# A change to a kernel

A Trainium2 kernel in raw Bass. Each change is traced through the code before it is run; then its result is given, and at the end why.

## The reference

~~~python
import numpy as np
import jax
import jax.numpy as jnp
def _softmax(x, axis=-1):
    return jax.nn.softmax(x, axis=axis)
def _gelu(x):
    return jax.nn.gelu(x, approximate=True)
def _silu(x):
    return jax.nn.silu(x)
def _sigmoid(x):
    return jax.nn.sigmoid(x)
def _layernorm(x, axis=-1, eps=1e-05):
    m = jnp.mean(x, axis=axis, keepdims=True)
    v = jnp.var(x, axis=axis, keepdims=True)
    return (x - m) / jnp.sqrt(v + eps)
def _scatter_add(tgt, idx, src, axis=0):
    return tgt.at[idx].add(src)
def _segment_sum(src, seg, n):
    return jax.ops.segment_sum(src, seg, n)
kernel_name = 'mk_sandwich_d1_jaxref_r8_dda21e'
def setup_inputs(seed: int=0):
    np.random.seed(seed)
    _w = jnp.asarray
    def _L0_attn_setup():
        import jax, jax.numpy as jnp
        import numpy as np
        B, S, D, H = (4, 256, 128, 16)
        HEAD = D // H
        DENOM = float(np.sqrt(D))
        def _split_heads(x):
            b, s, _ = x.shape
            return x.reshape(b, s, H, HEAD).transpose(0, 2, 1, 3)
        key = jax.random.key(seed)
        ks = jax.random.split(key, 5)
        scale = 1.0 / np.sqrt(D)
        return {'hidden_state': jax.random.normal(ks[0], (B, S, D), dtype=jnp.float32), 'attention_mask': jnp.ones((B, S), dtype=jnp.int32), 'w_q': jax.random.normal(ks[1], (D, D), dtype=jnp.float32) * scale, 'w_k': jax.random.normal(ks[2], (D, D), dtype=jnp.float32) * scale, 'w_v': jax.random.normal(ks[3], (D, D), dtype=jnp.float32) * scale, 'w_o': jax.random.normal(ks[4], (D, D), dtype=jnp.float32) * scale}
    _L0_attn_in = _L0_attn_setup()
    def _L0_ffn_setup():
        import jax, jax.numpy as jnp
        import numpy as np
        HIDDEN = 128
        INTER = 512
        NUM_EXPERTS = 8
        TOP_K = 2
        EPS = 1e-05
        def _layer_norm(x, g, b):
            m = jnp.mean(x, axis=-1, keepdims=True)
            v = jnp.mean(jnp.square(x - m), axis=-1, keepdims=True)
            return (x - m) * jax.lax.rsqrt(v + EPS) * g + b
        key = jax.random.key(seed)
        ks = jax.random.split(key, 8)
        s = 0.02
        return {'x': jax.random.normal(ks[0], (4, 256, HIDDEN), dtype=jnp.float32), 'ln1_g': jnp.ones((HIDDEN,), jnp.float32), 'ln1_b': jnp.zeros((HIDDEN,), jnp.float32), 'attn_w': jax.random.normal(ks[1], (HIDDEN, HIDDEN), jnp.float32) * s, 'ln2_g': jnp.ones((HIDDEN,), jnp.float32), 'ln2_b': jnp.zeros((HIDDEN,), jnp.float32), 'gate_w': jax.random.normal(ks[2], (NUM_EXPERTS, HIDDEN), jnp.float32) * s, 'gate_proj': jax.random.normal(ks[3], (NUM_EXPERTS, INTER, HIDDEN), jnp.float32) * s, 'up_proj': jax.random.normal(ks[4], (NUM_EXPERTS, INTER, HIDDEN), jnp.float32) * s, 'down_proj': jax.random.normal(ks[5], (NUM_EXPERTS, HIDDEN, INTER), jnp.float32) * s}
    _L0_ffn_in = _L0_ffn_setup()
    _d = {'L0_attn_hidden_state': _L0_attn_in['hidden_state'], 'L0_attn_attention_mask': _L0_attn_in['attention_mask'], 'L0_attn_w_q': _L0_attn_in['w_q'], 'L0_attn_w_k': _L0_attn_in['w_k'], 'L0_attn_w_v': _L0_attn_in['w_v'], 'L0_attn_w_o': _L0_attn_in['w_o'], 'L0_ffn_ln1_g': _L0_ffn_in['ln1_g'], 'L0_ffn_ln1_b': _L0_ffn_in['ln1_b'], 'L0_ffn_attn_w': _L0_ffn_in['attn_w'], 'L0_ffn_ln2_g': _L0_ffn_in['ln2_g'], 'L0_ffn_ln2_b': _L0_ffn_in['ln2_b'], 'L0_ffn_gate_w': _L0_ffn_in['gate_w'], 'L0_ffn_gate_proj': _L0_ffn_in['gate_proj'], 'L0_ffn_up_proj': _L0_ffn_in['up_proj'], 'L0_ffn_down_proj': _L0_ffn_in['down_proj']}
    _x0 = _d['L0_attn_hidden_state']
    _d['L0_attn_hidden_state'] = jax.random.normal(jax.random.fold_in(jax.random.key(seed), 1), (8, 256, 128), dtype=_x0.dtype)
    del _x0
    return _d
def reference(L0_attn_hidden_state, L0_attn_attention_mask, L0_attn_w_q, L0_attn_w_k, L0_attn_w_v, L0_attn_w_o, L0_ffn_ln1_g, L0_ffn_ln1_b, L0_ffn_attn_w, L0_ffn_ln2_g, L0_ffn_ln2_b, L0_ffn_gate_w, L0_ffn_gate_proj, L0_ffn_up_proj, L0_ffn_down_proj):
    def _L0_attn_ref(hidden_state, attention_mask, w_q, w_k, w_v, w_o):
        import jax, jax.numpy as jnp
        import numpy as np
        B, S, D, H = (4, 256, 128, 16)
        HEAD = D // H
        DENOM = float(np.sqrt(D))
        def _split_heads(x):
            b, s, _ = x.shape
            return x.reshape(b, s, H, HEAD).transpose(0, 2, 1, 3)
        q = _split_heads(hidden_state @ w_q.T)
        k = _split_heads(hidden_state @ w_k.T)
        v = _split_heads(hidden_state @ w_v.T)
        qk = jnp.einsum('bhqd,bhkd->bhqk', q, k) / DENOM
        attn = jax.nn.softmax(qk, axis=-1)
        ctx = jnp.einsum('bhqk,bhkd->bhqd', attn, v)
        ctx = ctx.transpose(0, 2, 1, 3).reshape(hidden_state.shape[0], hidden_state.shape[1], D)
        return ctx @ w_o.T
    def _L0_ffn_ref(x, ln1_g, ln1_b, attn_w, ln2_g, ln2_b, gate_w, gate_proj, up_proj, down_proj):
        import jax, jax.numpy as jnp
        import numpy as np
        HIDDEN = 128
        INTER = 512
        NUM_EXPERTS = 8
        TOP_K = 2
        EPS = 1e-05
        def _layer_norm(x, g, b):
            m = jnp.mean(x, axis=-1, keepdims=True)
            v = jnp.mean(jnp.square(x - m), axis=-1, keepdims=True)
            return (x - m) * jax.lax.rsqrt(v + EPS) * g + b
        B, S, H = x.shape
        h = x + jnp.einsum('bsh,oh->bso', _layer_norm(x, ln1_g, ln1_b), attn_w)
        t = _layer_norm(h, ln2_g, ln2_b).reshape(-1, H)
        T = t.shape[0]
        logits = jnp.einsum('th,eh->te', t, gate_w)
        top_vals, top_idx = jax.lax.top_k(logits, TOP_K)
        rw = jax.nn.softmax(top_vals, axis=-1)
        comb = jnp.zeros((T, NUM_EXPERTS), dtype=t.dtype)
        comb = comb.at[jnp.arange(T)[:, None], top_idx].add(rw)
        out = jnp.zeros_like(t)
        for e in range(NUM_EXPERTS):
            g = jnp.einsum('th,ih->ti', t, gate_proj[e])
            u = jnp.einsum('th,ih->ti', t, up_proj[e])
            oe = jnp.einsum('ti,hi->th', jax.nn.silu(g) * u, down_proj[e])
            out = out + comb[:, e:e + 1] * oe
        return h + out.reshape(B, S, H)
    x = L0_attn_hidden_state
    x = x + _layernorm(_L0_attn_ref(_layernorm(x, axis=-1), L0_attn_attention_mask, L0_attn_w_q, L0_attn_w_k, L0_attn_w_v, L0_attn_w_o), axis=-1)
    x = x + _layernorm(_L0_ffn_ref(_layernorm(x, axis=-1), L0_ffn_ln1_g, L0_ffn_ln1_b, L0_ffn_attn_w, L0_ffn_ln2_g, L0_ffn_ln2_b, L0_ffn_gate_w, L0_ffn_gate_proj, L0_ffn_up_proj, L0_ffn_down_proj), axis=-1)
    return x
_drawn_inputs = setup_inputs
def setup_inputs(seed=0):
    import zlib
    import numpy as np
    out = dict(_drawn_inputs(seed))
    spreads = {'L0_ffn_ln1_g': (1.0, 0.6),
     'L0_ffn_ln1_b': (0.0, 0.8),
     'L0_ffn_ln2_g': (1.0, 0.6),
     'L0_ffn_ln2_b': (0.0, 0.8)}
    factors = {'L0_ffn_gate_w': 8.0,
     'L0_ffn_gate_proj': 8.0,
     'L0_ffn_up_proj': 8.0,
     'L0_ffn_down_proj': 8.0}
    for name, (base, spread) in spreads.items():
        noise = np.random.default_rng([zlib.crc32(name.encode()), seed]).standard_normal(out[name].shape)
        drawn = base * np.exp(spread * noise) if base else spread * noise
        out[name] = jnp.asarray(drawn.astype(out[name].dtype))
    for name, factor in factors.items():
        out[name] = (out[name] * factor).astype(out[name].dtype)
    return out
~~~

## The kernel

This version passes the check below. Parts that the changes do not touch are left out, as marked.

~~~python
from contextlib import ExitStack
import concourse.bass as bass
from concourse import mybir
P = 128
F32 = mybir.dt.float32
BF16 = mybir.dt.bfloat16
U32 = mybir.dt.uint32
I32 = mybir.dt.int32
ALU = mybir.AluOpType
ACT = mybir.ActivationFunctionType
AX = mybir.AxisListType
# ... lines 12 to 17 stand in the diff
EXPERTS = 8
TOP = 2
LAG = 2
RING = 4
ROW = 132
C_IDENT, C_UPPER, C_ONES, C_IOTA, C_REGION, C_DEST = 0, 128, 256, 384, 400, 416
C_LOWER, C_STEP, C_TILE, C_PAD, C_SHARE, C_END = 424, 488, 504, 544, 676, 684
class Batch:
    def __init__(self, n, parity, pair):
        self.n, self.parity, self.pair = n, parity, pair
    def plus(self, d):
        p = self.parity + d
        return Batch(self.n + d, p % 2, self.pair + p // 2)
def fixed(n):
    return Batch(n, n % 2, n // 2)
class Tile:
    def __init__(self, n, slot, round_):
        self.n, self.slot, self.parity, self.round = n, slot, slot % 2, round_
    def plus(self, d):
        s = self.slot + d
        return Tile(self.n + d, s % RING, self.round + s // RING)
def fixed_tile(n):
    return Tile(n, n % RING, n // RING)
def block_kernel(nc, x, wqk, wv, wo, attn_w, gate_w, norms, gate_up, down, consts, out):
    NB, S, D = x.shape
    QT = S // P
    NT = NB * QT
    TOKENS = NB * S
    INTER = down.shape[1] // EXPERTS
# ... lines 47 to 50 left out
    SCALE = 1.0 / float(D) ** 0.5
# ... lines 52 to 56 left out
    ys = nc.dram_tensor("routed_results", [TOP * TOKENS, D], F32, kind="Internal").ap()
    ctx = ExitStack()
    with ctx:
        def sb(name, shape, dt=F32):
            return ctx.enter_context(nc.sbuf_tensor(name, shape, dt))
        def bank(name):
            return ctx.enter_context(nc.psum_tensor(name, [P, 512], F32))
        def sem(name):
            return ctx.enter_context(nc.semaphore(name))
# ... lines 66 to 72 left out
        neg_half = sb("neg_half", [P, NT])
# ... lines 74 to 84 left out
        x2_sb = sb("x2_sb", [P, NT, D])
        h_sb = sb("h_sb", [P, NT, D])
# ... lines 87 to 95 left out
        stacks = sb("stacks", [P, 2, 2, HEADS, S], BF16)
        q_stack, k_stack = stacks[:, 0], stacks[:, 1]
# ... lines 98 to 134 left out
        before = sb("before", [P, 2, EXPERTS], BF16)
# ... lines 136 to 139 left out
        slot = sb("slot", [P, 2, TOP * QT], U32)
        gate_up_sb = sb("gate_up_sb", [P, EXPERTS * 2 * INTER])
        down_sb = sb("down_sb", [P, EXPERTS * INTER])
# ... lines 143 to 156 left out
        rows_in = sb("rows_in", [P, RING, ROW])
# ... lines 158 to 160 left out
        hidT = sb("hidT", [P, 2, INTER])
        dest = sb("dest", [P, RING], U32)
        weight = sb("weight", [P, RING])
        res = sb("res", [P, RING, D])
        room = stacks[:, :, :, :, :].rearrange("p w a h s -> p (w a h s)").bitcast(F32)
# ... lines 166 to 177 stand in the diff
        s_cst, s_wqk, s_wvo, s_wffn = sem("consts_in"), sem("wqk_in"), sem("small_weights_in"), sem("ffn_weights_in")
        s_xin = [sem("x_in_0"), sem("x_in_1"), sem("x_in_rest")]
        s_const_b, s_stack_ones, s_vzero, s_rows0 = sem("bf16_consts"), sem("stack_ones"), sem("v_ones"), sem("rows_cleared")
        s_xst, s_xmv, s_xve, s_xr = sem("x_stats"), sem("x_mean_var"), sem("x_var_eps"), sem("x_rstd")
        s_half = sem("exponents_ready")
        s_xnb, s_xnow, s_ynb, s_znb, s_hnb = sem("x_bias"), sem("x_scales_at_hand"), sem("y_bias"), sem("z_bias"), sem("h_bias")
        s_xn, s_xnT_ps, s_xnT = sem("x_normed"), sem("xT_in_psum"), sem("xT_in_sbuf")
        s_qk_ps, s_hi, s_rest, s_mid, s_lo = sem("qk_in_psum"), sem("high_part"), sem("rest_after_high"), sem("middle_part"), sem("low_part")
        s_parts = [sem("parts_in_dram_0"), sem("parts_in_dram_1")]
        s_stack = [[sem(f"stack_in_{p}{f}") for f in range(2)] for p in range(2)]
        s_v_ps, s_v = sem("v_in_psum"), sem("v_in_sbuf")
        s_smax_ps, s_smax = sem("max_scores_in_psum"), sem("max_found")
        s_sh_hi, s_sh, s_shT_ps, s_shT = sem("shift_high"), sem("shift_low"), sem("shiftT_in_psum"), sem("shiftT_in_sbuf")
        s_shin = [sem("shift_rows_in_0"), sem("shift_rows_in_1")]
        s_sexp_ps, s_exp, s_pv = sem("exp_scores_in_psum"), sem("probs_ready"), sem("pv_group_done")
        s_u = sem("pv_bank_copied")
        s_uT, s_den, s_ctx = sem("ctx_tile_in_psum"), sem("denominators_inverted"), sem("ctx_tile_ready")
        s_ctxT_ps, s_ctxT, s_y_ps, s_y = sem("ctxT_in_psum"), sem("ctxT_in_sbuf"), sem("y_in_psum"), sem("y_in_sbuf")
        s_yst, s_ymv, s_yve, s_yr, s_yn, s_x2 = sem("y_stats"), sem("y_mean_var"), sem("y_var_eps"), sem("y_rstd"), sem("y_normed"), sem("x2_ready")
        s_zst, s_zmv, s_zve, s_zr, s_z, s_zn = sem("x2_stats"), sem("x2_mean_var"), sem("x2_var_eps"), sem("x2_rstd"), sem("z_ready"), sem("z_normed")
        s_znT_ps, s_znT, s_aw_ps, s_h = sem("znT_in_psum"), sem("znT_in_sbuf"), sem("attn_w_in_psum"), sem("h_ready")
        s_hst, s_hmv, s_hve, s_hr, s_hn = sem("h_stats"), sem("h_mean_var"), sem("h_var_eps"), sem("h_rstd"), sem("h_normed")
        s_tT_ps, s_tT, s_lg_ps, s_lg = sem("tT_in_psum"), sem("tT_in_sbuf"), sem("logits_in_psum"), sem("logits_in_sbuf")
        s_top, s_idx, s_oh, s_chb, s_inb, s_bef = sem("top_values"), sem("top_indices"), sem("one_hots"), sem("chosen_bf16"), sem("batch_counted"), sem("counts_before")
        s_gap, s_gape, s_gaps, s_w0, s_w1 = sem("logit_gap"), sem("gap_exp"), sem("gap_sum"), sem("weight_0"), sem("weight_1")
        s_pl_ps, s_pl, s_slot = sem("places_in_psum"), sem("chosen_places_in_sbuf"), sem("slots_ready")
        s_hn2, s_dst = sem("rows_copied"), sem("destinations_written")
        s_scat = [sem("rows_scattered_0"), sem("rows_scattered_1")]
        s_cnt_ps, s_tab = sem("counts_in_psum"), sem("table_step")
        s_pad = sem("padding_written")
        s_rin = [sem(f"rows_in_{i}") for i in range(RING)]
        s_wn, s_rT_ps, s_rT = sem("expert_weights_placed"), sem("rowsT_in_psum"), sem("rowsT_in_sbuf")
# ... lines 210 to 222 stand in the diff
            return SCATTER * (b.pair + 1) + 16 * b.parity
        def wait(eng, s, value, own=False):
            if not isinstance(value, int) or value > 0:
                eng.wait_ge(s, value)
                if own and not isinstance(value, int):
                    eng.nop(nofuse=True)
        def pipeline(eng, step):
            step(fixed(-1), a=True, m=True, e=False, c=False, d=False, first=True)
            step(fixed(0), a=True, m=True, e=True, c=False, d=False)
            step(fixed(1), a=True, m=True, e=True, c=True, d=False)
            with eng.Fori(0, (NB - 4) // 2) as i:
                step(Batch(i * 2 + 2, 0, i + 1), a=True, m=True, e=True, c=True, d=True)
                step(Batch(i * 2 + 3, 1, i + 1), a=True, m=True, e=True, c=True, d=True)
            step(fixed(NB - 2), a=False, m=True, e=True, c=True, d=True)
            step(fixed(NB - 1), a=False, m=False, e=True, c=True, d=True)
            step(fixed(NB), a=False, m=False, e=False, c=True, d=True)
            step(fixed(NB + 1), a=False, m=False, e=False, c=False, d=True)
        def max_turn(s, m, e, h):
            if h < LAG:
                return (s, HEADS - LAG + h) if e else None
            return (s.plus(1), h - LAG) if m else None
        def tiles(eng, body):
            for n in range(RING):
                body(fixed_tile(n), first=n == 0)
            with eng.Fori(1, TILES // RING - 1) as i:
                for slot in range(RING):
# ... lines 249 to 258 stand in the diff
        def _(sp):
            sp.dma_start(x_sb[:, 0:QT, :], x[0].rearrange("(t p) d -> p t d", p=P)).then_inc(s_xin[0], 16)
            sp.dma_start(cst[:, :], consts).then_inc(s_cst, 16)
            sp.dma_start(wqk_sb[:, :, :], wqk).then_inc(s_wqk, 16)
            sp.dma_start(x_sb[:, QT:2 * QT, :], x[1].rearrange("(t p) d -> p t d", p=P)).then_inc(s_xin[1], 16)
            sp.dma_start(wv_sb[:, :], wv).then_inc(s_wvo, 16)
            sp.dma_start(wo_sb[:, :], wo).then_inc(s_wvo, 16)
            sp.dma_start(attn_w_sb[:, :], attn_w).then_inc(s_wvo, 16)
            sp.dma_start(gate_w_sb[:, :], gate_w).then_inc(s_wvo, 16)
            sp.dma_start(norms_sb[:, :], norms).then_inc(s_wvo, 16)
            sp.dma_start(x_sb[:, 2 * QT:NT, :], x[2:NB].rearrange("b (t p) d -> p (b t) d", p=P)).then_inc(s_xin[2], 16)
            def send_parts(b):
                wait(sp, s_lo, b.n + 1, own=True)
                for f in range(2):
                    sp.dma_start(parts_dram[b.parity, f].rearrange("w i c t -> c (w i) t"),
                                 parts[64 * f:64 * f + 64, b.parity].rearrange("c w i t -> c (w i) t")).then_inc(s_parts[f], 16)
            def stack(b, f, between=lambda: None):
                wait(sp, s_parts[f], 16 * (b.n + 1), own=True)
                wait(sp, s_sexp_ps, (b.n - 2) * HEADS + HD * f + HD, own=True)
                k_parts = parts_dram[b.parity, f, 1].rearrange("i (d s) t -> (i d) (s t)", s=HD)
                sp.dma_start(k_stack[0:STACK, b.parity, HD * f:HD * f + HD, :],
                             k_parts.unsqueeze(0).to_broadcast([PARTS, PARTS * HD, HD * S])).then_inc(s_stack[b.parity][f], 16)
                for i in range(PARTS):
# ... lines 282 to 284 left out
                    sp.dma_start(q_stack[24 * i:24 * i + 24, b.parity, HD * f:HD * f + HD, :],
                                 q_part.unsqueeze(0).to_broadcast([PARTS, HD, HD * S])).then_inc(s_stack[b.parity][f], 16)
            def shift_rows(b, f):
                wait(sp, s_shT, 2 * b.n + f + 1, own=True)
                sp.dma_start(q_stack[STACK:STACK + SHIFT_ROWS, b.parity, HD * f:HD * f + HD, :], shiftT[:, f, :]
                             ).then_inc(s_shin[f], 16)
            def step(s, a, m, e, c, d, first=False):
                if first:
                    for b in (s.plus(1), s.plus(2)):
# ... lines 294 to 304 stand in the diff
                elif m:
# ... lines 306 to 313 stand in the diff
                row = sp.value_load(pad_at[0:1, e_:e_ + 1], min_val=0, max_val=EXPERTS * REGION - P)
                sp.dma_start(xs[bass.ds(row, P), :], cst[:, C_PAD:C_PAD + ROW]).then_inc(s_pad, 16)
            sp.wait_ge(s_pad, 16 * EXPERTS)
            for p in range(2):
                sp.wait_ge(s_scat[p], scattered(fixed(NB - 2 + p)))
            def load_rows(t, first=False, last=False):
                row = sp.value_load(table[0:1, 0, at(t.n)], min_val=0, max_val=EXPERTS * REGION)
                wait(sp, s_rT_ps, t.n - RING + 1, own=True)
                wait(sp, s_aux, t.n - RING + 1, own=True)
                sp.dma_start(rows_in[:, t.slot, :], xs[bass.ds(row, P), :]).then_inc(s_rin[t.slot], 16)
# ... lines 324 to 344 stand in the diff
            def shift_T(b, f, before_this):
                pe.wait_ge(s_sh, 2 * b.n + f + 1)
                before_this()
                for t in range(QT):
# ... lines 349 to 367 left out
            def max_scores(b, h):
                if h % 8 == 0:
                    pe.wait_ge(s_stack[b.parity][h // 8], 16 * 4 * (b.pair + 1))
# ... lines 371 to 429 left out
            def step(s, a, m, e, c, d, first=False):
                A, M, C, D_ = s.plus(2), s.plus(1), s.plus(-1), s.plus(-2)
                nothing = lambda: None
                if first:
                    x_T(M, nothing)
                    project_qk(M)
                    x_T(A, lambda: wait(pe, s_rest, M.n + 1))
                    project_qk(A)
                for h in range(HEADS):
# ... lines 439 to 449 left out
                    if h == 2 and a and e:
                        x_T(A, lambda: wait(pe, s_shT, 2 * s.n + 1))
                    if h == 3 and e:
                        shift_T(s, 1, (lambda: wait(pe, s_xnT, A.n + 1)) if a else (lambda: wait(pe, s_shT, 2 * s.n + 1)))
                    if h == 2 and d:
                        if not m:
                            wait(pe, s_pl, D_.n)
# ... lines 457 to 471 left out
                    if h == 9 and m:
                        project_v(M, (lambda: wait(pe, s_rest, A.n + 1)) if a else (lambda: wait(pe, s_shT, 2 * s.n + 2)))
                    if h == 9 and e:
                        pv(s, 1)
                    if h == 9 and d:
                        h_T(D_)
                    if h == 11 and m:
                        shift_T(M, 0, lambda: wait(pe, s_v, M.n + 1))
                    if h == 11 and d:
                        two_tiles(D_, ps_d, s_tT, D_.n + 1, tT, gate_w_sb[:, :], EXPERTS, s_lg_ps)
                    if h == 13 and e:
                        pv(s, 2)
                    if h == 15 and d:
                        wait(pe, s_lg, D_.n + 1)
                        places(D_)
            pe.wait_ge(s_cst, 16)
            pe.wait_ge(s_const_b, 3)
            pe.wait_ge(s_wqk, 16)
            pe.wait_ge(s_wvo, 16 * 5)
            pipeline(pe, step)
            pe.wait_ge(s_bef, NB + 1)
# ... lines 493 to 499 stand in the diff
                wait(pe, s_rT, t.n - 1)
                nc.tensor.transpose(ps_rT[p][:, 0:P], rows_in[:, t.slot, 0:P], ident).then_inc(s_rT_ps, 1)
            def gate_and_up(t):
                p = t.parity
# ... lines 504 to 512 left out
            def down_product(t):
                p = t.parity
                col = pe.value_load(table[0:1, 2, at(t.n)], min_val=0, max_val=(EXPERTS - 1) * INTER)
# ... lines 516 to 533 left out
        def _(act):
# ... lines 535 to 543 left out
            def normed(src, dst, r, nb, done):
                for t in range(QT):
                    nc.scalar.activation(dst(t), src(t), ACT.Identity, bias=nb(t), scale=r(t)).then_inc(done, 1)
# ... lines 547 to 568 left out
            def exps(b, h):
# ... lines 570 to 573 left out
                nc.scalar.activation(probs[:, h % 8, :, :].rearrange("p t s -> p (t s)"), ps_exp[h % 2][:, :], ACT.Exp,
                                     scale=SCALE).then_inc(s_exp, 1)
# ... lines 576 to 586 left out
            def affine(b, ready, dst, done, k):
                wait(act, ready, b.n + 1)
                nc.scalar.activation(dst, ps_d[:, 0:S], ACT.Identity, bias=norms_sb[:, k + 1:k + 2],
                                     scale=norms_sb[:, k:k + 1]).then_inc(done, 1)
# ... lines 591 to 593 left out
            def step(s, a, m, e, c, d, first=False):
                A, M, C, D_ = s.plus(2), s.plus(1), s.plus(-1), s.plus(-2)
# ... lines 596 to 606 left out
                for h in range(HEADS):
# ... lines 608 to 637 left out
                    if h == 14 and d:
                        gap_exp(D_)
            act.wait_ge(s_half, 1)
            nc.scalar.activation(table_loaded[:, :], neg_half[:, 0:1], ACT.Exp)
            pipeline(act, step)
            def row_T(t):
                wait(act, s_rT_ps, t.n + 1)
                wait(act, s_up, t.n - 1)
                nc.scalar.activation(rT[:, t.parity, :], ps_rT[t.parity][:, 0:P], ACT.Identity, bias=norms_sb[:, 3:4],
                                     scale=norms_sb[:, 2:3]).then_inc(s_rT, 1)
            def silu_of(t, first=False, last=False):
                if first:
                    row_T(t)
                if not last:
                    row_T(t.plus(1))
                wait(act, s_gate, t.n + 1)
# ... lines 654 to 664 stand in the diff
                for t in range(QT):
                    nc.vector.bn_stats(st[:, t, :], src(t)).then_inc(s_st, 1)
                wait(dve, s_st, 2 * b.n + 2, own=True)
                for t in range(QT):
                    nc.vector.bn_aggr(mv[:, t, :], st[:, t, :]).then_inc(s_mv, 1)
            def x_stats(first, last):
                for t in range(first, last):
                    nc.vector.bn_stats(x_st[:, t, :], x_sb[:, t, :]).then_inc(s_xst, 1)
                dve.wait_ge(s_xst, last)
                for t in range(first, last):
                    nc.vector.bn_aggr(x_mv[:, t, :], x_st[:, t, :]).then_inc(s_xmv, 1)
            def x_scales(b):
                dve.wait_ge(s_xnb, min(b.n + 1, 3) if isinstance(b.n, int) else 3)
                nc.vector.tensor_copy(x_now[:, b.parity], x_rn[:, :, tiles_of(b)]).then_inc(s_xnow, 1)
# ... lines 679 to 713 left out
            def h_out(b):
                wait(dve, s_aw_ps, b.n + 1)
                nc.vector.tensor_tensor(h_sb[:, tiles_of(b), :], ps_d[:, 0:S].rearrange("p (t d) -> p t d", t=QT), z[:, :, :],
                                        ALU.add).then_inc(s_h, 1)
                wait(dve, s_h, b.n + 1, own=True)
# ... lines 719 to 721 left out
            def top_two(b):
                wait(dve, s_lg, b.n + 1, own=True)
                for t in range(QT):
                    nc.vector.max(top8[:, t, :], logits[:, t, :]).then_inc(s_top, 1)
                wait(dve, s_top, 2 * b.n + 2, own=True)
# ... lines 727 to 729 left out
            def one_hots(b):
                wait(dve, s_idx, 2 * b.n + 2)
                nc.vector.tensor_tensor(chosen[:, :, :, :], iota8.unsqueeze(1).to_broadcast([P, TOP, QT, EXPERTS]),
                                        idx8[:, :, 0:TOP].rearrange("p t k -> p k t").unsqueeze(3).to_broadcast([P, TOP, QT, EXPERTS]),
                                        ALU.is_equal).then_inc(s_oh, 1)
            def both_choices(b):
                wait(dve, s_oh, b.n + 1)
                nc.vector.tensor_tensor(chosen_b[:, b.parity], chosen[:, 0], chosen[:, 1], ALU.add).then_inc(s_chb, 1)
            def slots_and_counts(b):
                wait(dve, s_pl_ps, b.n + 1)
                nc.vector.tensor_tensor(place_c[:, :, :], chosen[:, :, :, :].rearrange("p c t e -> p c (t e)"),
                                        ps_d[:, 0:16].unsqueeze(1).to_broadcast([P, TOP, 16]), ALU.mult).then_inc(s_pl, 1)
                wait(dve, s_chb, b.n + 1)
                nc.vector.tensor_tensor(in_batch[:, :], chosen_b[:, b.parity, 0, :], chosen_b[:, b.parity, 1, :], ALU.add).then_inc(s_inb, 1)
                wait(dve, s_pl, b.n + 1)
                with nc.allow_low_precision(reason="the sum is a whole number below 2 ** 24"):
                    nc.vector.tensor_reduce(slot[:, b.parity, :], place_c[:, :, :].rearrange("p c (t e) -> p (c t) e", e=EXPERTS),
                                            AX.X, ALU.add).then_inc(s_slot, 1)
                wait(dve, s_inb, b.n + 1)
                nc.vector.tensor_tensor(before[:, 1 - b.parity, :], before[:, b.parity, :], in_batch[:, :], ALU.add).then_inc(s_bef, 1)
# ... lines 750 to 757 stand in the diff
                    x_stats(2 * QT, NT)
                for h in range(HEADS):
                    if h == 0 and a and not first:
                        x_scales(A)
# ... lines 762 to 768 left out
                    if h == 0 and d:
                        zn_of(D_)
# ... lines 771 to 776 left out
                    if h == 4 and d:
                        wait(dve, s_z, 2 * D_.n + 2)
# ... lines 779 to 785 left out
                    if h == 9 and c:
                        wait(dve, s_y, C.n + 1, own=True)
# ... lines 788 to 794 left out
                    if h == 12 and d:
                        top_two(D_)
                    if h == 12 and d:
                        one_hots(D_)
                    if h == 13 and d:
                        both_choices(D_)
                    if h == 13 and c:
                        wait(dve, s_x2, C.n + 1, own=True)
                        stats(C, lambda t: x2_sb[:, tile_at(C, t), :], z_st, z_mv, s_zst, s_zmv)
                    if h == 15 and d:
                        slots_and_counts(D_)
            dve.wait_ge(s_cst, 16)
            nc.vector.tensor_copy(ident_b[:, :], ident).then_inc(s_const_b, 1)
            nc.vector.tensor_copy(upper_b[:, :], cst[:, C_UPPER:C_UPPER + P]).then_inc(s_const_b, 1)
            nc.vector.tensor_copy(ones_b[:, :], cst[:, C_ONES:C_ONES + P]).then_inc(s_const_b, 1)
            nc.vector.tensor_copy(before[:, 0, :], cst[:, C_SHARE:C_END]).then_inc(s_bef, 1)
            dve.wait_ge(s_bef, 1)
# ... lines 812 to 818 stand in the diff
                steps[0] += 1
                instruction.then_inc(s_tab, 1)
                dve.wait_ge(s_tab, steps[0])
            def row_of(column, n):
                return cst[:, column:column + n]
# ... lines 824 to 828 left out
            link(nc.vector.tensor_reduce(n_tiles[:, :], tile_gt[:, :, :], AX.X, ALU.add))
            link(nc.vector.tensor_tensor(tile_lo[:, :, :], n_tiles[:, :].unsqueeze(1).to_broadcast([P, EXPERTS, EXPERTS]), tri, ALU.mult))
            link(nc.vector.tensor_reduce(tile_end[:, :], tile_lo[:, :, :], AX.X, ALU.add))
# ... lines 832 to 835 left out
            link(nc.vector.tensor_reduce(tile_e[:, :], past[:, :, :], AX.X, ALU.add))
            link(nc.vector.tensor_reduce(tile_s[:, :], past_n[:, :, :], AX.X, ALU.add))
            link(nc.vector.tensor_tensor(tile_row[:, 0, :], row_of(C_TILE, TILES), tile_s[:, :], ALU.subtract))
            link(nc.vector.tensor_scalar(tile_w[:, 1, :], tile_e[:, :], EXPERTS - 0.5, float(P), ALU.is_lt, ALU.mult))
            link(nc.vector.tensor_tensor(tile_row[:, 1, :], tile_row[:, 0, :], tile_w[:, 1, :], ALU.mult))
            link(nc.vector.scalar_tensor_tensor(table[:, 0, :], tile_e[:, :], float(REGION), tile_row[:, 1, :], ALU.mult, ALU.add))
            link(nc.vector.tensor_scalar(table[:, 1, :], tile_e[:, :], float(EXPERTS - 1), float(2 * INTER), ALU.min, ALU.mult))
# ... lines 843 to 849 stand in the diff
                wait(dve, s_ysc[p], t.round * 16)
                nc.vector.tensor_copy(dest[:, p:p + 1], rows_in[:, p, P + 1:P + 2])
                nc.vector.tensor_copy(weight[:, p:p + 1], rows_in[:, p, P:P + 1]).then_inc(s_aux, 1)
            def hidden(t):
# ... lines 854 to 858 left out
            def result(t):
                p = t.slot
# ... lines 861 to 863 left out
            def place_weights(t):
                col = dve.value_load(table[0:1, 1, at(t.n)], min_val=0, max_val=(EXPERTS - 1) * 2 * INTER)
                wait(dve, s_up, t.n - 1)
                nc.vector.tensor_copy(w_now[:, t.parity, :], gate_up_sb[:, bass.ds(col, 2 * INTER)]).then_inc(s_wn, 1)
            def tile_elementwise(t, first=False, last=False):
                if first:
                    place_weights(t)
                if not last:
                    place_weights(t.plus(1))
                aux(t)
                hidden(t)
                if not first:
                    result(t.plus(-1))
# ... lines 877 to 895 stand in the diff
                wait(pool, s_mv, 2 * b.n + 2, own=True)
                nc.gpsimd.tensor_scalar(ve[:, :], mv[:, :, 1], EPS, None, ALU.add).then_inc(s_ve, 1)
                nc.gpsimd.tensor_scalar(nm[:, :], mv[:, :, 0], -1.0, None, ALU.mult).then_inc(s_ve, 1)
                wait(pool, s_ve, 2 * b.n + 2, own=True)
                nc.gpsimd.tensor_tensor(r[:, :], ve[:, :], neg_half[:, 0:QT], ALU.pow).then_inc(s_r, 1)
                wait(pool, s_r, b.n + 1, own=True)
                nc.gpsimd.tensor_tensor(nb[:, :], nm[:, :], r[:, :], ALU.mult).then_inc(s_nb, 1)
            def low_part(b):
                wait(pool, s_mid, b.n + 1, own=True)
                nc.gpsimd.tensor_tensor(parts[:, b.parity, :, 2, :], rest1[:, :, :], parts[:, b.parity, :, 1, :],
                                        ALU.subtract).then_inc(s_lo, 1)
            def x_rstd(first, last, count):
                pool.wait_ge(s_xmv, last)
                nc.gpsimd.tensor_scalar(x_ve[:, first:last], x_mv[:, first:last, 1], EPS, None, ALU.add).then_inc(s_xve, 1)
                nc.gpsimd.tensor_scalar(neg_mean[:, first:last], x_mv[:, first:last, 0], -1.0, None, ALU.mult).then_inc(s_xve, 1)
                pool.wait_ge(s_xve, 2 * count)
                nc.gpsimd.tensor_tensor(x_rn[:, 0, first:last], x_ve[:, first:last], neg_half[:, 0:last - first], ALU.pow).then_inc(s_xr, 1)
# ... lines 913 to 915 left out
            def x2(b):
                wait(pool, s_yn, 2 * b.n + 2, own=True)
                nc.gpsimd.tensor_tensor(x2_sb[:, tiles_of(b), :], yn[:, :, :], x_sb[:, tiles_of(b), :], ALU.add).then_inc(s_x2, 1)
            def z_rstd(b):
                wait(pool, s_zmv, 2 * b.n + 2, own=True)
                nc.gpsimd.tensor_scalar(z_ve[:, 0, :], z_mv[:, :, 1], EPS, None, ALU.add).then_inc(s_zve, 1)
                nc.gpsimd.tensor_scalar(z_ve[:, 1, :], z_mv[:, :, 1], 1.0 + EPS, EPS * EPS, ALU.mult, ALU.add).then_inc(s_zve, 1)
                nc.gpsimd.tensor_scalar(neg_mean_z[:, :], z_mv[:, :, 0], -1.0, None, ALU.mult).then_inc(s_zve, 1)
                wait(pool, s_zve, 3 * b.n + 3, own=True)
                nc.gpsimd.tensor_tensor(z_r[:, :, :].rearrange("p a t -> p (a t)"), z_ve[:, :, :].rearrange("p a t -> p (a t)"),
                                        neg_half[:, 0:2 * QT], ALU.pow).then_inc(s_zr, 1)
                wait(pool, s_zr, b.n + 1, own=True)
                nc.gpsimd.tensor_tensor(z_nb[:, :], neg_mean_z[:, :], z_r[:, 0, :], ALU.mult).then_inc(s_znb, 1)
            def copy_rows(b):
                wait(pool, s_hn, 2 * b.n + 2, own=True)
                nc.gpsimd.tensor_scalar(rows[:, b.parity, :, 1, 0:P], rows[:, b.parity, :, 0, 0:P], 1.0, 0.0, ALU.mult, ALU.add).then_inc(s_hn2, 1)
                at = rows[:, b.parity, :, :, P + 1]
                nc.gpsimd.tensor_scalar(at, at, float(2 * S), None, ALU.add).then_inc(s_dst, 1)
            def weights(b):
                wait(pool, s_gape, b.n + 1, own=True)
                nc.gpsimd.tensor_scalar(gap_s[:, :], gap_e[:, :], 1.0, None, ALU.add).then_inc(s_gaps, 1)
                wait(pool, s_gaps, b.n + 1, own=True)
                nc.gpsimd.tensor_tensor(rows[:, b.parity, :, 0, P], gap_s[:, :], neg_one[:, :], ALU.pow).then_inc(s_w0, 1)
                wait(pool, s_w0, b.n + 1, own=True)
                nc.gpsimd.tensor_tensor(rows[:, b.parity, :, 1, P], gap_e[:, :], rows[:, b.parity, :, 0, P], ALU.mult).then_inc(s_w1, 1)
            def scatter(b):
                wait(pool, s_hn2, b.n + 1, own=True)
                wait(pool, s_dst, b.n + 1, own=True)
                wait(pool, s_w1, b.n + 1, own=True)
                wait(pool, s_slot, b.n + 1, own=True)
# ... lines 946 to 952 left out
            def step(s, a, m, e, c, d, first=False):
                C, D_ = s.plus(-1), s.plus(-2)
                if first:
                    low_part(s.plus(1))
                    low_part(s.plus(2))
# ... lines 958 to 963 left out
                    pool.wait_ge(s_cst, 16)
                    nc.gpsimd.tensor_copy(rows[:, :, :, :, P + 1], cst[:, C_DEST:C_DEST + 8].rearrange("p (a t c) -> p a t c", a=2, t=QT)
                                          ).then_inc(s_rows0, 1)
                    pool.wait_ge(s_rows0, 2)
# ... lines 968 to 974 stand in the diff
                if a and e:
                    low_part(s.plus(2))
                if d:
                    copy_rows(D_)
# ... lines 979 to 982 left out
                if d:
                    weights(D_)
                    scatter(D_)
            nc.gpsimd.memset(neg_half[:, :], -0.5).then_inc(s_half, 1)
# ... lines 987 to 989 left out
            nc.gpsimd.memset(stacks[:, 0].rearrange("p a h s -> p (a h s)").bitcast(F32), 0.0).then_inc(s_stack_ones, 1)
            pipeline(pool, step)
            pool.wait_ge(s_tab, TABLE_STEPS)
            def scatter_results(t):
                p = t.slot
                wait(pool, s_res, t.n + 1, own=True)
                nc.gpsimd.indirect_dma_start(
                    out=ys[:, :], out_offset=bass.IndirectOffsetOnAxis(ap=dest[:, p:p + 1], axis=0),
                    in_=res[:, p, :], in_offset=None,
                    bounds_check=TOP * TOKENS - 1, oob_is_err=False).then_inc(s_ysc[p], 16)
            def tile_moves(t, first=False, last=False):
                if not first:
                    scatter_results(t.plus(-1))
# ... lines 1003 to 1027 stand in the diff
    c[:, C_UPPER:C_UPPER + P] = np.triu(np.ones((P, P)), 1)
    c[:, C_ONES:C_ONES + P] = 1.0
    c[:, C_IOTA:C_IOTA + 16] = np.tile(np.arange(EXPERTS), 2)
    c[:, C_REGION:C_REGION + 16] = np.tile(np.arange(EXPERTS) * region, 2)
    for parity in range(2):
        for t in range(2):
            for k in range(TOP):
# ... lines 1035 to 1039 left out
    c[:, C_PAD + P + 1] = TOP * tokens
    return c
def layouts(np, v):
# ... lines 1043 to 1048 left out
    gate_up = np.stack([gate, up], axis=2).reshape(d, -1)
    down = v["L0_ffn_down_proj"].transpose(0, 2, 1)
    down = down.reshape(EXPERTS, -1, P, d).transpose(2, 0, 1, 3).reshape(P, -1)
# ... lines 1052 to 1073 left out
~~~

## The check

Each version is built for the chip and then run in the instruction-level simulator with its race detector on. The run must end, and the outputs must be finite and agree with the reference within bounds. A version can fail by a data race, a semaphore race, a deadlock, NaN or inf, wrong values, a read of memory that it has not written, or a refusal by the build. The simulator fills memory that was never written with NaN and refuses most reads of bytes that still belong to an earlier tile. The race detector takes semaphore waits and drains, with what follows from them, as order. Queue order serves between TensorE's matmuls and transposes, except in the row-tile case below; on another engine it does not order a compute instruction's write after an earlier compute instruction's read, whatever the distance. It also counts as data races, when nothing orders them, two engines on one PSUM bank and 32-partition quadrant, reads included; two matmuls from different row tiles of one tiling mode into one bank and quadrant; and two Pool instructions in which different Q7 cores both read or both write the same 16 partitions, the cores being counted from each operand's start partition. A wait on an engine's compute instruction covers its earlier compute instructions. Most reads of SBUF or PSUM bytes last written under another tensor's name are refused, padding included.

## Change 1, to the kernel above

~~~diff
--- before.py
+++ after.py
@@ -12,6 +12,7 @@
 EPS = 1e-5
 HEADS = 16
 HD = 8
+TWO_ONES = 1.00196075439453125
 PARTS = 3
 STACK = PARTS * PARTS * HD
 SHIFT_ROWS = 2
@@ -166,12 +167,12 @@
         ya = room[:, 0:TOP * NT * D].rearrange("p (c t d) -> p c t d", c=TOP, d=D)
         o1 = on = room[:, TOP * NT * D:(TOP + 1) * NT * D].rearrange("p (t d) -> p t d", d=D)
         o2 = x3 = room[:, (TOP + 1) * NT * D:(TOP + 2) * NT * D].rearrange("p (t d) -> p t d", d=D)
-        o_st = sb("o_st", [P, RING, QT, 6])
-        o_mv = sb("o_mv", [P, RING, QT, 2])
-        o_ve = sb("o_ve", [P, RING, QT])
-        neg_mean_o = sb("neg_mean_o", [P, RING, QT])
-        o_r = sb("o_r", [P, RING, QT])
-        o_nb = sb("o_nb", [P, RING, QT])
+        o_st = sb("o_st", [P, 2, 2 * QT, 6])
+        o_mv = sb("o_mv", [P, 2, 2 * QT, 2])
+        o_ve = sb("o_ve", [P, 2, 2 * QT])
+        neg_mean_o = sb("neg_mean_o", [P, 2, 2 * QT])
+        o_r = sb("o_r", [P, 2, 2 * QT])
+        o_nb = sb("o_nb", [P, 2, 2 * QT])
         ps = [bank(f"ps{i}") for i in range(8)]
         ps_max, ps_exp, ps_pv, ps_a, ps_c, ps_d = ps[0:2], ps[2:4], ps[4], ps[5], ps[6], ps[7]
         ps_gate, ps_up, ps_rT, ps_res = ps[0:2], ps[2:4], ps[4:6], ps[6:8]
@@ -210,13 +211,16 @@
         s_gate, s_up, s_silu, s_hid = sem("gate_in_psum"), sem("up_in_psum"), sem("silu_ready"), sem("hidden_ready")
         s_res_ps, s_aux, s_res = sem("result_in_psum"), sem("weight_and_destination"), sem("result_ready")
         s_ysc = [sem(f"results_scattered_{i}") for i in range(RING)]
-        s_ya = [sem(f"results_in_{i}") for i in range(RING)]
+        s_ya = [sem("results_in_0"), sem("results_in_1")]
         s_o1, s_o2, s_ost, s_omv, s_ove, s_or, s_on, s_x3 = (sem("h_plus_first"), sem("ffn_out"), sem("ffn_stats"), sem("ffn_mean_var"),
                                                             sem("ffn_var_eps"), sem("ffn_rstd"), sem("ffn_normed"), sem("x3_ready"))
         s_onb, s_out = sem("ffn_bias"), sem("out_written")
         block = ctx.enter_context(nc.Block())
         def tiles_of(b):
             return at(b.n * QT, QT)
+        UT = 2 * QT
+        def unit(u):
+            return at(u.n * UT, UT)
         def tile_at(b, t):
             return at(b.n * QT + t)
         def scattered(b):
@@ -249,10 +253,10 @@
                     body(Tile(i * RING + slot, slot, i))
             for n in range(TILES - RING, TILES):
                 body(fixed_tile(n), last=n == TILES - 1)
-        def batches(eng, body):
-            with eng.Fori(0, NB // RING) as i:
-                for slot in range(RING):
-                    body(Tile(i * RING + slot, slot, i))
+        def units(eng, body):
+            with eng.Fori(0, NB // 4) as i:
+                for slot in range(2):
+                    body(Tile(i * 2 + slot, slot, i))
         def at(n, k=1):
             return slice(n, n + k) if isinstance(n, int) else bass.ds(n, k)
         @block.sync
@@ -294,11 +298,14 @@
                         send_parts(b)
                         stack(b, 0)
                         stack(b, 1)
-                    sp.dma_start(down_sb[:, :], down).then_inc(s_wffn, 16)
                     shift_rows(s.plus(1), 0)
                     return
                 if e:
                     shift_rows(s, 1)
+                    for w_sb, w in ((gate_up_sb, gate_up), (down_sb, down)):
+                        share = w.shape[1] // NB
+                        cols = slice(s.n * share, s.n * share + share) if isinstance(s.n, int) else bass.ds(s.n * share, share)
+                        sp.dma_start(w_sb[:, cols], w[:, cols]).then_inc(s_wffn, 16)
                 if a:
                     send_parts(s.plus(2))
                     stack(s.plus(2), 0, between=lambda: shift_rows(s.plus(1), 0))
@@ -306,8 +313,7 @@
                     shift_rows(s.plus(1), 0)
                 if a:
                     stack(s.plus(2), 1)
-            sp.dma_start(gate_up_sb[:, :], gate_up).then_inc(s_wffn, 16)
-            sp.wait_ge(s_stack_ones, 2)
+            sp.wait_ge(s_stack_ones, 3)
             pipeline(sp, step)
             sp.wait_ge(s_tab, TABLE_STEPS)
             for e_ in range(EXPERTS):
@@ -324,21 +330,21 @@
             tiles(sp, load_rows)
             for s_ in s_ysc:
                 sp.wait_ge(s_, TILES // RING * 16)
-            ys_v = ys.rearrange("(c b t p) d -> b p c t d", c=TOP, t=QT, p=P)
-            out_v = out.rearrange("b (t p) d -> b p t d", p=P)
-            def load(b):
+            ys_v = ys.rearrange("(c t p) d -> p c t d", c=TOP, p=P)
+            out_v = out.rearrange("b (t p) d -> p (b t) d", p=P)
+            def load(n):
                 for c in range(TOP):
-                    sp.dma_start(ya[:, c, tiles_of(b), :], ys_v[at(b.n), :, c, :, :].rearrange("b p t d -> (b p) t d")
-                                 ).then_inc(s_ya[b.slot], 16)
-            def store(b):
-                wait(sp, s_x3, b.n + 1, own=True)
-                sp.dma_start(out_v[at(b.n)].rearrange("b p t d -> (b p) t d"), x3[:, tiles_of(b), :]).then_inc(s_out, 16)
-            for n in range(RING):
-                load(fixed_tile(n))
-            for n in range(RING, NB):
-                sp.wait_ge(s_onb, n - RING + 1)
-                load(fixed_tile(n))
-            batches(sp, store)
+                    sp.dma_start(ya[:, c, n * UT:n * UT + UT, :], ys_v[:, c, n * UT:n * UT + UT, :]).then_inc(s_ya[n % 2], 16)
+            def store(u):
+                for k in range(2):
+                    wait(sp, s_x3, 2 * u.n + k + 1, own=True)
+                    tiles_ = at(u.n * UT + k * QT, QT)
+                    sp.dma_start(out_v[:, tiles_, :], x3[:, tiles_, :]).then_inc(s_out, 16)
+            for n in range(NB // 2):
+                if n >= 2:
+                    sp.wait_ge(s_onb, n - 1)
+                load(n)
+            units(sp, store)
             sp.wait_ge(s_out, 16 * NB)
         @block.tensor
         def _(pe):
@@ -493,7 +499,7 @@
             pe.wait_ge(s_pl, NB)
             nc.tensor.matmul(ps_c[:, 0:EXPERTS], ones_b[:, :], before[:, NB % 2, :], start=True, stop=True).then_inc(s_cnt_ps, 1)
             pe.wait_ge(s_tab, TABLE_STEPS)
-            pe.wait_ge(s_wffn, 32)
+            pe.wait_ge(s_wffn, 32 * NB)
             def rows_T(t):
                 p = t.parity
                 wait(pe, s_rin[t.slot], t.round * 16 + 16)
@@ -654,11 +660,12 @@
                 wait(act, s_hid, t.n - 1)
                 nc.scalar.activation(silu[:, t.parity, :], ps_gate[t.parity][:, :], ACT.Silu).then_inc(s_silu, 1)
             tiles(act, silu_of)
-            def normed_o(b):
-                wait(act, s_onb, b.n + 1)
-                normed(lambda t: o2[:, tile_at(b, t), :], lambda t: on[:, tile_at(b, t), :],
-                       lambda t: o_r[:, b.slot, t:t + 1], lambda t: o_nb[:, b.slot, t:t + 1], s_on)
-            batches(act, normed_o)
+            def normed_o(u):
+                wait(act, s_onb, u.n + 1)
+                for t in range(UT):
+                    nc.scalar.activation(on[:, at(u.n * UT + t), :], o2[:, at(u.n * UT + t), :], ACT.Identity,
+                                         bias=o_nb[:, u.slot, t:t + 1], scale=o_r[:, u.slot, t:t + 1]).then_inc(s_on, 1)
+            units(act, normed_o)
         @block.vector
         def _(dve):
             def stats(b, src, st, mv, s_st, s_mv):
@@ -750,8 +757,6 @@
             def step(s, a, m, e, c, d, first=False):
                 A, M, C, D_ = s.plus(2), s.plus(1), s.plus(-1), s.plus(-2)
                 if first:
-                    x_scales(M)
-                    x_scales(A)
                     rest_of(M)
                     rest_of(A)
                     dve.wait_ge(s_xin[2], 16)
@@ -812,7 +817,10 @@
             for b in range(2):
                 dve.wait_ge(s_xin[b], 16)
                 x_stats(b * QT, b * QT + QT)
-            nc.vector.memset(k_stack, 1.0).then_inc(s_stack_ones, 1)
+            for b in range(2):
+                x_scales(fixed(b))
+            for p in range(2):
+                nc.vector.memset(stacks[:, 1, p].rearrange("p h s -> p (h s)").bitcast(F32), TWO_ONES).then_inc(s_stack_ones, 1)
             pipeline(dve, step)
             steps = [0]
             def link(instruction):
@@ -843,7 +851,7 @@
             link(nc.vector.tensor_scalar(table[:, 2, :], tile_e[:, :], float(EXPERTS - 1), float(INTER), ALU.min, ALU.mult))
             link(nc.vector.tensor_tensor(pad_at[:, :], cnt[:, :], region_base[:, 0:EXPERTS], ALU.add))
             assert steps[0] == TABLE_STEPS
-            dve.wait_ge(s_wffn, 32)
+            dve.wait_ge(s_wffn, 32 * NB)
             def aux(t):
                 p = t.slot
                 wait(dve, s_rin[p], t.round * 16 + 16)
@@ -877,19 +885,19 @@
                 if last:
                     result(t)
             tiles(dve, tile_elementwise)
-            def add(b):
-                n = b.n
-                dve.wait_ge(s_ya[b.slot], b.round * 32 + 32)
-                nc.vector.tensor_tensor(o1[:, tiles_of(b), :], ya[:, 0, tiles_of(b), :], h_sb[:, tiles_of(b), :], ALU.add).then_inc(s_o1, 1)
+            def add(u):
+                n, p = u.n, u.slot
+                dve.wait_ge(s_ya[p], u.round * 32 + 32)
+                nc.vector.tensor_tensor(o1[:, unit(u), :], ya[:, 0, unit(u), :], h_sb[:, unit(u), :], ALU.add).then_inc(s_o1, 1)
                 wait(dve, s_o1, n + 1)
-                nc.vector.tensor_tensor(o2[:, tiles_of(b), :], ya[:, 1, tiles_of(b), :], o1[:, tiles_of(b), :], ALU.add).then_inc(s_o2, 1)
+                nc.vector.tensor_tensor(o2[:, unit(u), :], ya[:, 1, unit(u), :], o1[:, unit(u), :], ALU.add).then_inc(s_o2, 1)
                 wait(dve, s_o2, n + 1, own=True)
-                for t in range(QT):
-                    nc.vector.bn_stats(o_st[:, b.slot, t, :], o2[:, tile_at(b, t), :]).then_inc(s_ost, 1)
-                wait(dve, s_ost, n * 2 + 2, own=True)
-                for t in range(QT):
-                    nc.vector.bn_aggr(o_mv[:, b.slot, t, :], o_st[:, b.slot, t, :]).then_inc(s_omv, 1)
-            batches(dve, add)
+                for t in range(UT):
+                    nc.vector.bn_stats(o_st[:, p, t, :], o2[:, at(n * UT + t), :]).then_inc(s_ost, 1)
+                wait(dve, s_ost, n * UT + UT, own=True)
+                for t in range(UT):
+                    nc.vector.bn_aggr(o_mv[:, p, t, :], o_st[:, p, t, :]).then_inc(s_omv, 1)
+            units(dve, add)
         @block.gpsimd
         def _(pool):
             def rstd(b, mv, ve, nm, r, nb, s_mv, s_ve, s_r, s_nb):
@@ -968,7 +976,7 @@
                     nc.gpsimd.dma_start(xs[EXPERTS * REGION:EXPERTS * REGION + P, :], cst[:, C_PAD:C_PAD + ROW]).then_inc(s_scat[1], 16)
                     x_rstd(2 * QT, NT, 3)
                 if d:
-                    prev = D_.plus(-1)
+                    prev = D_.plus(-2 if isinstance(D_.n, int) else -1)
                     if not isinstance(prev.n, int) or prev.n >= 0:
                         wait(pool, s_scat[prev.parity], scattered(prev), own=True)
                     rstd(D_, h_mv, h_ve, neg_mean_h, h_r, h_nb, s_hmv, s_hve, s_hr, s_hnb)
@@ -1003,25 +1011,20 @@
                 if last:
                     scatter_results(t)
             tiles(pool, tile_moves)
-            def rstd_o(b):
-                n, p = b.n, b.slot
-                wait(pool, s_omv, n * 2 + 2, own=True)
+            def finish(u):
+                n, p = u.n, u.slot
+                wait(pool, s_omv, n * UT + UT, own=True)
                 nc.gpsimd.tensor_scalar(o_ve[:, p, :], o_mv[:, p, :, 1], EPS, None, ALU.add).then_inc(s_ove, 1)
                 nc.gpsimd.tensor_scalar(neg_mean_o[:, p, :], o_mv[:, p, :, 0], -1.0, None, ALU.mult).then_inc(s_ove, 1)
                 wait(pool, s_ove, 2 * n + 2, own=True)
-                nc.gpsimd.tensor_tensor(o_r[:, p, :], o_ve[:, p, :], neg_half[:, 0:QT], ALU.pow).then_inc(s_or, 1)
+                nc.gpsimd.tensor_tensor(o_r[:, p, :], o_ve[:, p, :], neg_half[:, 0:UT], ALU.pow).then_inc(s_or, 1)
                 wait(pool, s_or, n + 1, own=True)
                 nc.gpsimd.tensor_tensor(o_nb[:, p, :], neg_mean_o[:, p, :], o_r[:, p, :], ALU.mult).then_inc(s_onb, 1)
-            def finish(b):
-                wait(pool, s_on, b.n * 2 + 2, own=True)
-                nc.gpsimd.tensor_tensor(x3[:, tiles_of(b), :], on[:, tiles_of(b), :], x2_sb[:, tiles_of(b), :], ALU.add).then_inc(s_x3, 1)
-            with pool.Fori(0, NB // RING) as i:
-                for first_ in range(0, RING, 2):
-                    pair = [Tile(i * RING + first_ + k, first_ + k, i) for k in range(2)]
-                    for b in pair:
-                        rstd_o(b)
-                    for b in pair:
-                        finish(b)
+                for k in range(2):
+                    tiles_ = at(n * UT + k * QT, QT)
+                    wait(pool, s_on, n * UT + k * QT + QT, own=True)
+                    nc.gpsimd.tensor_tensor(x3[:, tiles_, :], on[:, tiles_, :], x2_sb[:, tiles_, :], ALU.add).then_inc(s_x3, 1)
+            units(pool, finish)
 def constants(np, tokens, batch, region):
     c = np.zeros((P, C_END), np.float32)
     c[:, C_IDENT:C_IDENT + P] = np.eye(P)
~~~

### Trace

1. The hunks in order.
   - Adds `TWO_ONES = 1.00196075439453125`.
   - Reshapes `o_st`, `o_mv`, `o_ve`, `neg_mean_o`, `o_r`, `o_nb` from `RING, QT` to `2, 2 * QT`.
   - `s_ya` goes from four semaphores to two. Adds `UT` and `unit`. `batches` becomes `units`.
   - SP: the two whole weight loads become 1/NB column shares, sent in each `e` step. The `s_stack_ones` wait goes from 2 to 3.
   - SP tail: loads per unit, stores per half unit.
   - PE and DVE wait `s_wffn` at `32 * NB`.
   - ACT: `normed_o` per unit.
   - DVE: `x_scales` for batches 0 and 1 moves ahead of the pipeline. The bf16 memset of `k_stack` becomes two fp32 memsets of `TWO_ONES`. `add` works per unit.
   - Pool: the scatter wait uses D_-2 for fixed steps. `rstd_o` and `finish` are merged.

2. Sizes. The o_ buffers keep the same count, 4*QT = 8 = 2*4, so there is no growth. NB=8, QT=2, NT=16, UT=4.

3. Weight shares. `gate_up` has 8*2*512 = 8192 columns, a share of 1024. `down` has 4096 columns, a share of 512. `e` is true for s.n = 0, 1, then 2..5 in the loop, then 6 and 7: eight steps. Two DMAs each of 16 give 16*16 = 256 = 32*8. All columns are covered, and the only waits ask for the full total, so no partial count can pass. Nothing printed reads these buffers before `wait_ge(s_wffn, 32 * NB)`.

4. `x_scales` moved. Does it wait on something that now comes later? It waits `s_xnb` at 1, then 2, fed by Pool from `s_xmv`, which the `x_stats` calls just above increment. Before, only the memset, which has no wait, stood between these places. Pool's memset of `stacks[:, 0]` has no wait of its own on DVE. The Pool lines that issue the first `x_rstd` calls are left out, but the order of dependencies is unchanged. `fixed(0)` and `fixed(1)` equal the old M and A, so there is no new cycle.

5. `s_stack_ones`: DVE adds 2 (p = 0, 1) and Pool adds 1, total 3. SP waits for 3 before the first `stack` DMAs, so the K writes follow the memsets.

6. The scatter wait. Does D_-2 protect `rows` and `slot`?
   - In the loop `D_.n` is not an int, so the wait stays on D_-1. At i = 0, s = 2 this asks `s_scat[1]` for 16, the padding DMA.
   - At s = 6, D_ = 4 waits for batch 2, which has the same parity as the `rows` half rewritten. s = 7 waits for 3, s = 8 for 4, s = 9 for 5.
   - Each parity half is therefore free before `rstd(D_)`, and everything that rewrites `rows` and `slot` for D_ follows from its `s_hnb`.
   - Per parity, the next scatter comes after the full count of the previous one, so no other increment can fill it. This closes.

7. Tail loads. `Fori(0, 2)` with two slots gives units 0..3, and `load` runs for n = 0..3. Each unit adds 32 to `s_ya[n % 2]`; DVE waits `round * 32 + 32`, that is 32 then 64. Load 2 goes only after `s_onb` ≥ 1 and load 3 after ≥ 2. `s_onb` u+1 comes after DVE's wait on unit u, so increments of two units do not mix in one wait. SP stores after all loads, and Pool's `finish` needs no store, so there is no cycle.

8. Reuse of the two o_ slots, unit 2 over unit 0.
   - DVE writes `o_st[:, 0]` after `s_ya[0]` ≥ 64, which follows `s_onb` ≥ 1. That follows `s_omv` ≥ 4, Pool's reads of `o_mv` and the last read of `neg_mean_o`.
   - Pool rewrites `o_r` and `o_nb` after its own wait on `s_on` 4 in `finish(0)`, so ACT's reads are done.
   - `neg_half[:, 0:UT]` is within its NT columns.
   - Counts: `s_on` is 4u+2 then 4u+4, `s_x3` ends at 8, and `s_out` gets 8*16 = 128 = 16*NB.
   - Aliases: `on` over `o1` and `x3` over `o2` are written after `s_onb` and `s_on`, which follow their readers.

9. Layouts. `(c t p)` with t = 16 is the old `(c b t p)`, since b and t are adjacent. `out` as `p (b t) d` merges because S = QT*P, as the x load's `p (b t) d` does. `room` uses 4096 + 2048 + 2048 of 16384 fp32 words.

10. `TWO_ONES` itself. The memset writes one fp32 word over two bf16 elements of `k_stack`, so the word must be two copies of bf16 1.0, 0x3F80. That word is 0x3F803F80, whose mantissa field is 0x3F80 = 16256, giving 1 + 16256/8388608 = 1 + 127/65536 = 1.0019378662109375.

11. The constant in the code is 1.00196075439453125. Its fraction is 257/131072 (1/131072 = 7.62939453125e-6, times 257 = 0.00196075439453125), which is 16448/8388608. 16448 = 0x4040, so the stored word is 0x3F804040. The high half is 0x3F80 = 1.0. The low half is 0x4040: exponent field 128, mantissa 0x40, which is 1.5*2 = 3.0. Each pair along s then holds a 1.0 and a 3.0, not two ones.

12. Is that data overwritten before use? `stack` writes `k_stack[0:STACK]`, rows 0..71 only. Rows 72 and 73 keep the memset. `shift_rows` places the high and low parts of the shift in `q_stack[STACK:STACK + SHIFT_ROWS]`, opposite those rows. In the contraction half of the keys get the shift once and the other half get it three times. The scores matmul lines are left out, but rows 72 and 73 of K have no other printed writer, and the shift reaches the scores only through them.

13. Size of the effect. A softmax is unchanged by a shift equal for all keys, but not by one that differs between alternate keys. Scores over 8 head dimensions have a spread near 2.8 and a maximum over 256 keys of roughly 8. With `SCALE` 1/sqrt(128) = 0.088, the surplus of two shifts is about 1.4 in the exponent, so half the keys weigh about a quarter of their due. The denominator uses the same exponentials, so only a factor equal for all keys cancels. The attention output is then layernormed, which keeps the error at full size. Values stay finite: the extra term mostly lowers the exponent.

14. Weighing. Semaphore counts, slot reuse, layouts and the later scatter wait all close. The certain fault is the bit pattern of `TWO_ONES`, on every schedule and for every batch: the forecast is finite but wrong output. The remaining doubt is the unprinted score matmul.

Verdict before the run: it gives wrong values (chance of passing: 4 in 100).

### Result

The version gave wrong values.

~~~text
output 0 (8, 256, 128): relative error 4.691e-01 (under 2e-2 is asked for); farthest at (4, 234, 71): -2.9307804107666016 for 3.2238612174987793
~~~

## Trying a fix

Steps 10 to 12 found this: TWO_ONES stores 0x3F804040, so keys in rows 72 and 73 of k_stack alternate 3.0 with 1.0. Output 0's relative error of 4.691e-01 against 2e-2 fits step 13's uneven shift. The repair must supply word 0x3F803F80, in the constant's only printed definition.

~~~diff
--- before.py
+++ after.py
@@ -13,5 +13,5 @@
 HEADS = 16
 HD = 8
-TWO_ONES = 1.00196075439453125
+TWO_ONES = 1.0019378662109375
 PARTS = 3
 STACK = PARTS * PARTS * HD
~~~

The new literal is 1 + 16256/8388608, exact in fp32, so both halves of each word are 0x3F80, bf16 1.0, as the earlier memset of 1.0 left them. All keys then get the same shift, which the softmax cancels. No count, wait or size changes. The weight shares, scatter wait and tail units close in the trace. A second numeric fault hidden under the large error remains possible, but no printed line points to one. Chance of passing: 95 in 100.

The patched version passed the check.

The pass confirms that the constant alone caused the error. The patch cures the fault, adds no order and gives up no part of the change; the patched version was not run on a chip. That every key then gets one shift rests on the left-out score matmul. No run tested the moved `x_scales`, the weight shares, the scatter wait or the per-unit tail alone. Besides its definition, the only printed line that uses `TWO_ONES` is the memset of the K half of `stacks`.

## Why change 1 failed

The deciding rule comes from the code and from fp32 and bf16 arithmetic: an fp32 memset through `bitcast(F32)` stores its word unconverted, so each 16-bit half must itself be the bf16 value wanted. Before the change, `nc.vector.memset(k_stack, 1.0)` wrote at the tensor's own dtype, so each element became 1.0 whatever the word looked like. A chip would be harmed too: the bits follow from the fp32 value and the bitcast in the code, not from any checker rule.

The trace in hindsight. Steps 10 to 12 decided it, and their arithmetic holds when recounted. Step 9 is false in one number: `stacks` holds 2*2*16*256 = 16384 bf16 elements per partition, so `room` has 8192 fp32 words, not 16384, and 4096 + 2048 + 2048 fill it exactly. It still fits, so the verdict did not depend on this. Step 12 is too broad in saying that rows 72 and 73 of K have no other printed writer: `room` covers all of `stacks`, so the tail writes `o1`, `o2`, `on` and `x3` over them. Those writes come after the attention is done, so the memset's bits are still the ones that the scores read. Step 12 also rested on the left-out score matmul for how the rows are used, and step 13's sizes (spread near 2.8, exponent surplus about 1.4) are estimates that no run shows. Step 4 rested partly on the left-out Pool lines that issue the first `x_rstd` calls. The patched version keeps all the rest of the change and passes, which settles the doubts over the moved `x_scales`, the `D_.plus(-2 ...)` wait, the weight shares and the reshaped tail together, as far as this check goes.

To carry over. When a memset of narrow elements is replaced by one of wider words through a bitcast, expand the literal to its bits and check each narrow half, then find which of those bytes survive later writes.
